# A change to a kernel

A Trainium2 kernel in raw Bass. Each change is traced through the code before it is run; then its result is given, and at the end why.

## The inputs

From the reference program:

~~~python
kernel_name = 'mk_adaln_d1_jaxref_r4_6be65d'
~~~

The reference program's inputs, by name, type and shape:

~~~text
L0_attn_x: float32 [2, 2048, 256]
L0_attn_Wq: float32 [256, 256]
L0_attn_Wk: float32 [256, 256]
L0_attn_Wv: float32 [256, 256]
L0_attn_Wo: float32 [256, 256]
L0_ffn_w1s: float32 [256, 1024]
L0_ffn_w2s: float32 [256, 1024]
L0_ffn_w3s: float32 [1024, 256]
L0_ffn_W1: float32 [8, 256, 1024]
L0_ffn_W2: float32 [8, 256, 1024]
L0_ffn_W3: float32 [8, 1024, 256]
L0_ffn_Wg: float32 [256, 8]
L0_c: float32 [2, 256]
L0_wmod: float32 [256, 1536]
~~~

## The kernel

This version passes the check below. Parts that the changes do not touch are left out, as marked.

~~~python
import concourse.bass as bass
from concourse import mybir
from contextlib import ExitStack
F32 = mybir.dt.float32
F32R = mybir.dt.float32r
BF16 = mybir.dt.bfloat16
F16 = mybir.dt.float16
I32 = mybir.dt.int32
U32 = mybir.dt.uint32
ALU = mybir.AluOpType
ACT = mybir.ActivationFunctionType
AX = mybir.AxisListType
ds = bass.ds
P = 128
B, S, D = 2, 2048, 256
T = B * S
KD = D // P
H, HD = 16, 16
F = 1024
KF = F // P
E = 8
CHUNKS = T // P
TILE = 256
SUB = TILE // P
STEPS = T // TILE
TILES_MAX = T // TILE + E
SORTED = (TILES_MAX + 1) * TILE
XROW = D + 2
EPS = 1e-5
MASKED = -1e30
RING = 3
QK_LOADS = 8
VROW = 50
VCOLS = 3 * HD + 1
PAIRS = H // 2
QUADS = H // 4
LOOPED = ((3, 15), (19, 28))
class OwnOrder:
    def __init__(self, eng, sem, passed=0):
        self.eng, self.sem, self.passed, self.n = eng, sem, passed, 0
    def __call__(self, ins):
        ins.then_inc(self.sem, 1)
        self.n += 1
    def wait(self):
        self.eng.wait_ge(self.sem, self.passed + self.n)
    def step(self, ins):
        self(ins)
        self.wait()
class Tensors:
    def __init__(self, nc, stack):
        self.nc, self.stack = nc, stack
    def sb(self, name, shape, dtype=F32):
        return self.stack.enter_context(self.nc.sbuf_tensor(name, shape, dtype))
    def ps(self, name, shape):
        return self.stack.enter_context(self.nc.psum_tensor(name, shape, F32))
    def sem(self, name):
        return self.stack.enter_context(self.nc.semaphore(name))
def rsqrt(nc, order, y, variance, v, t, g):
    n = y.shape[-1]
    order.step(nc.gpsimd.tensor_tensor(v, variance, g.eps[:, 0:n], ALU.add))
    order(nc.gpsimd.tensor_tensor(y, v, g.minus_half[:, 0:n], ALU.pow))
    order.step(nc.gpsimd.tensor_tensor(v, v, g.minus_half[:, 0:n], ALU.mult))
    order.step(nc.gpsimd.tensor_tensor(t, y, y, ALU.mult))
    order.step(nc.gpsimd.tensor_tensor(t, t, v, ALU.mult))
    order.step(nc.gpsimd.tensor_tensor(t, t, g.three_halves[:, 0:n], ALU.add))
    return nc.gpsimd.tensor_tensor(y, y, t, ALU.mult)
def apart(nc, g, cell=0):
    nc.vector.tensor_copy(g.scrap[:, cell:cell + 1], g.scrap[:, 1:2])
def apart_on_pool(nc, g, cell):
    return nc.gpsimd.tensor_tensor(g.scrap[:, cell:cell + 1], g.scrap[:, 1:2], g.scrap[:, 1:2], ALU.add)
def setup(nc, g, dram):
    with ExitStack() as stack:
# ... lines 73 to 78 left out
        zeros = g.zeros
# ... lines 80 to 83 left out
        silu_done, dve_own, pool_own, zeroed = (
            t.sem(n) for n in ("silu_done", "s_dve_own", "s_pool_own", "zeroed"))
        pad_out = g.pad_out
        with nc.Block() as block:
            @block.sync
            def _(sp):
# ... lines 90 to 101 left out
                sp.dma_start(dram["qk"].rearrange("a f t -> (a f) t")[:, 0:P].rearrange("(m p) t -> p m t", p=P),
                             zeros[:, 0:1, 0:P].broadcast_to([P, 8, P])).then_inc(pad_out, 16)
                sp.dma_start(dram["v"][0:P, :].rearrange("p (a b) -> p a b", a=2),
                             zeros[:, 0:2, 0:H * VROW // 4].rearrange("p a b -> p a b").bitcast(BF16)
# ... lines 106 to 135 left out
            @block.scalar
            def _(act):
                act.wait_ge(cond_in, 16)
                nc.scalar.activation(cond_e[:], cond[:], ACT.Exp, scale=-1.0).then_inc(act_done, 1)
                act.wait_ge(wq_in, 48)
                nc.scalar.activation(g.wqkv_hi[:, :, 0:D], wqkv[:, :, 0:D], ACT.Copy,
                                     scale=HD ** -0.5).then_inc(act_done, 1)
                nc.scalar.activation(g.wqkv_hi[:, :, D:3 * D], wqkv[:, :, D:3 * D], ACT.Copy).then_inc(act_done, 1)
            @block.vector
# ... lines 145 to 165 left out
            def _(pe):
                pe.wait_ge(silu_done, 1)
                pe.wait_ge(wmod_in, 16)
                for n in range(2 * KD):
                    for k in range(KD):
                        last = nc.tensor.matmul(col_ps[:, n * B:(n + 1) * B], wmod[:, k, n * P:(n + 1) * P],
                                                cond_silu[:, k, :], start=(k == 0), stop=(k == KD - 1))
                last.then_inc(col_done, 1)
def load_tokens(sp, g, dram, m, u):
    sp.dma_start(g.x[:, ds(m * SUB, SUB), 0:D],
                 dram["x"][ds(m * TILE, TILE), :].rearrange("(s p) d -> p s d", p=P)).then_inc(g.x_in[u], 16)
def project(nc, g, dram):
    with ExitStack() as stack:
        t = Tensors(nc, stack)
        xn = t.sb("xn", [P, 2, SUB, D])
# ... lines 181 to 186 left out
        mean_var = t.sb("mean_var", [P, 2, SUB, 2])
        newv = t.sb("newv", [P, 2, SUB])
        rstd = t.sb("rstd", [P, 2, SUB])
# ... lines 190 to 198 left out
        def steps(eng, body):
            with eng.Fori(0, STEPS // 2 - 2) as k:
                for u in range(2):
                    body(2 * k + u, u, k, None)
            for k in range(STEPS // 2 - 2, STEPS // 2):
                for u in range(2):
                    body(2 * k + u, u, k, 2 * k + u)
        def inside(n, ahead):
            return n is None or n + ahead < STEPS
        with nc.Block() as block:
# ... lines 209 to 232 left out
            def _(pool):
# ... lines 234 to 241 left out
                def find_rstd(m, u, passed):
                    order = OwnOrder(pool, s["pool_own"], passed)
                    pool.wait_ge(s["var_ready"], m + 1)
                    rsqrt(nc, order, rstd[:, u], mean_var[:, u, :, 1], newv[:, u], newt[:, u],
                          g).then_inc(s["rstd_ready"], 1)
                    return order.n
                per = 0
                for m in range(3):
                    per = find_rstd(m, m % 2, m * per)
                def body(n, u, k, last):
                    if inside(last, 3):
                        find_rstd(n + 3, 1 - u, (n + 3) * per)
                    pool.wait_ge(s["v_1"], n + 1)
                    for c in range(SUB):
                        last_ins = nc.gpsimd.tensor_tensor(
                            v_rows[:, u, c, :, 2 * HD:3 * HD], v_rest[:, c].rearrange("p (h d) -> p h d", h=H),
                            v_rows[:, u, c, :, HD:2 * HD], ALU.subtract)
                    last_ins.then_inc(s["v_split"], 1)
                steps(pool, body)
            @block.scalar
            def _(act):
                def evacuate_h(m, u, batch):
                    act.wait_ge(s["h_transposed"], m + 1)
                    for kd in range(KD):
                        sc = g.scale_a[:].rearrange("p b m -> p (b m)")[:, ds(batch * KD + kd, 1)]
                        sh = g.shift_a[:].rearrange("p b m -> p (b m)")[:, ds(batch * KD + kd, 1)]
                        nc.scalar.activation(h_t[:, u, kd], h_ps[:, kd], ACT.Identity, bias=sh, scale=sc)
                        last_ins = nc.scalar.activation(h_hi[:, u, kd], h_ps[:, kd], ACT.Identity, bias=sh, scale=sc)
                    last_ins.then_inc(s["hi_ready"], 1)
                for b in range(B):
                    act.wait_ge(s["rows_done"], b + 1)
                    nc.scalar.activation(g.gate_a[:, b, :], qk_ps[:, b, 0, 0:D], ACT.Copy)
                    nc.scalar.activation(g.shift_b[:, b, :], qk_ps[:, b, 0, D:2 * D], ACT.Copy)
# ... lines 275 to 278 left out
                def body(n, u, k, last):
                    if inside(last, 1):
                        evacuate_h(n + 1, 1 - u, (n + 1) // (STEPS // B))
                    act.wait_ge(s["qk_done"], n + 1)
                    act.wait_ge(qk_out[u], 16 * (k + 1))
                    for half in range(2):
                        last_ins = nc.scalar.activation(
                            qk[:, u, 0, 2 * half:2 * half + 2].rearrange("p m t -> p (m t)"),
                            qk_ps[:, u, half], ACT.Copy)
                    last_ins.then_inc(s["qk_hi"], 1)
                    act.wait_ge(s["v_done"], n + 1)
                    act.wait_ge(v_out[u], 16 * (k + 1))
                    nc.scalar.activation(v_rows[:, u, :, :, 0:HD], v_ps[:, u].rearrange("p c (h d) -> p c h d", h=H),
                                         ACT.Copy).then_inc(s["v_0"], 1)
                steps(act, body)
            @block.vector
            def _(dve):
                def take_stats(m, u, k, passed):
                    order = OwnOrder(dve, s["dve_own"], passed)
                    dve.wait_ge(x_in[u], 16 * (k + 1))
                    apart(nc, g)
                    for c in range(SUB):
                        order(nc.vector.bn_stats(stats[:, u, c], g.x[:, ds(m * SUB + c, 1), 0:D].rearrange("p a d -> p (a d)")))
                    order.wait()
                    apart(nc, g, cell=2)
                    for c in range(SUB):
                        last_ins = nc.vector.bn_aggr(mean_var[:, u, c], stats[:, u, c])
                    last_ins.then_inc(s["var_ready"], 1)
                    return order.n
                def normalise(m, u):
                    dve.wait_ge(s["rstd_ready"], m + 1)
                    for c in range(SUB):
                        last_ins = nc.vector.tensor_scalar(
                            xn[:, u, c], g.x[:, ds(m * SUB + c, 1), 0:D].rearrange("p a d -> p (a d)"),
                            mean_var[:, u, c, 0:1], rstd[:, u, c:c + 1], ALU.subtract, ALU.mult)
                    last_ins.then_inc(s["xn_ready"], 1)
                def rest_of_h(m, u):
                    dve.wait_ge(s["hi_ready"], m + 1)
                    nc.vector.tensor_tensor(h_lo[:, u], h_t[:, u], h_hi[:, u].bitcast(F32),
                                            ALU.subtract).then_inc(s["lo_ready"], 1)
                per = take_stats(0, 0, 0, 0)
                take_stats(1, 1, 0, per)
# ... lines 321 to 324 left out
                def body(n, u, k, last):
                    if inside(last, 1):
                        rest_of_h(n + 1, 1 - u)
                    if inside(last, 2):
                        dve.wait_ge(s["h_transposed"], n + 1)
                        normalise(n + 2, u)
                    if inside(last, 3):
                        take_stats(n + 3, 1 - u, k + 1 + u, (n + 3) * per)
                    dve.wait_ge(s["qk_hi"], n + 1)
                    for half in range(2):
                        last_ins = nc.vector.tensor_tensor(
                            qk[:, u, 1, 2 * half:2 * half + 2].rearrange("p m t -> p (m t)"), qk_ps[:, u, half],
                            qk[:, u, 0, 2 * half:2 * half + 2].rearrange("p m t -> p (m t)").bitcast(F32), ALU.subtract)
                    last_ins.then_inc(s["qk_split"], 1)
                    dve.wait_ge(s["v_0"], n + 1)
                    dve.wait_ge(s["v_split"], n + 2)
                    nc.vector.tensor_tensor(
                        v_rest[:].rearrange("p c (h d) -> p c h d", h=H),
                        v_ps[:, u].rearrange("p c (h d) -> p c h d", h=H), v_rows[:, u, :, :, 0:HD],
                        ALU.subtract).then_inc(s["v_rest_ready"], 1)
                    dve.wait_ge(s["v_rest_ready"], n + 3)
                    nc.vector.tensor_copy(v_rows[:, u, :, :, HD:2 * HD],
# ... lines 347 to 349 left out
            def _(pe):
                def transpose_h(m, u):
                    pe.wait_ge(s["xn_ready"], m + 1)
                    for kd in range(KD):
                        for c in range(SUB):
                            last_ins = nc.tensor.transpose(h_ps[:, kd, c * P:(c + 1) * P],
                                                           xn[:, u, c, kd * P:(kd + 1) * P], g.ident[:])
                    last_ins.then_inc(s["h_transposed"], 1)
                pe.wait_ge(g.wmod_rest_in, 16)
# ... lines 359 to 368 left out
                def body(n, u, k, last):
# ... lines 370 to 373 left out
                    for m in range(4):
                        products(nc, qk_ps[:, u, m // 2, (m % 2) * TILE:(m % 2 + 1) * TILE],
                                 [(g.wqkv_hi[:, kd, m * P:(m + 1) * P], g.wqkv_lo[:, kd, m * P:(m + 1) * P],
                                   h_hi[:, u, kd], h_lo[:, u, kd]) for kd in range(KD)], s["qk_done"] if m == 3 else None)
                    pe.wait_ge(s["v_rest_ready"], n + 1)
                    for c in range(SUB):
# ... lines 380 to 386 left out
def products(nc, out, operands, done):
    n = len(operands)
    for i, (l_hi, l_lo, r_hi, r_lo) in enumerate(operands):
        nc.tensor.matmul(out, l_lo, r_hi, start=(i == 0), stop=False)
        nc.tensor.matmul(out, l_hi, r_lo, start=False, stop=False)
        last = nc.tensor.matmul(out, l_hi, r_hi, start=False, stop=(i == n - 1))
    if done is not None:
        last.then_inc(done, 1)
    return last
def load_queries_and_keys(sp, g, dram, c, r):
    for part in range(4):
        rows = slice(part, P, 4)
        q = dram["qk"][part // 2, 0:D, ds(c * P + P, P)].rearrange("(h x) t -> x h t", x=2 * HD)
        k = dram["qk"][part % 2, D:2 * D, ds(c * P, 2 * P)].rearrange("(h x) t -> x h t", x=2 * HD)
        sp.dma_start(g.q_stack[rows, r].bitcast(F32), q).then_inc(g.qk_in[r], 16)
        sp.dma_start(g.k_stack[rows, r].bitcast(F32), k).then_inc(g.qk_in[r], 16)
def load_values(sp, g, dram, c, r):
    sp.dma_start(g.v_win[:, r], dram["v"][ds(c * P, 2 * P), :].rearrange("(w p) n -> p w n", p=P)
                 ).then_inc(g.v_in[r], 16)
def attend(nc, g, dram):
    with ExitStack() as stack:
        t = Tensors(nc, stack)
        q_stack, k_stack, v_win, qk_in, v_in = g.q_stack, g.k_stack, g.v_win, g.qk_in, g.v_in
        neg_max = t.sb("neg_max", [P, RING, 4])
        probs = t.sb("probs", [P, 2, 4, P])
        pt = t.sb("pt", [P, RING, 2, 4, P], F16)
        pt_prev = t.sb("pt_prev", [P, RING, 2, 4, P], F16)
        v_minus = t.sb("v_minus", [P, RING, H * VROW], BF16)
        wo_gated = t.sb("wo_gated", [P, B, KD, D])
        inverse = t.sb("inverse_sums", [P, 2, PAIRS])
        att_raw = t.sb("att_raw", [P, 2, PAIRS, HD])
        att = t.sb("att", [P, 2, PAIRS, HD])
        att_t = t.sb("att_t", [P, KD, P])
        stats = t.sb("stats2", [P, 6])
        mean_var = t.sb("mean_var2", [P, 2])
        newv = t.sb("newv2", [P, 1])
        rstd = t.sb("rstd2", [P, 1])
        newt = t.sb("newt2", [P, 1])
        xn = t.sb("xn2", [P, D])
        h = t.sb("h2", [P, RING, D])
        h_t = t.sb("h2_t", [P, KD, P])
        s_ps = t.ps("s_ps", [P, 2, 2, 512])
        pt_ps = t.ps("pt_ps", [P, 2, 512])
        o_ps = t.ps("o_ps", [P, 512])
        rows_ps = t.ps("rows_ps", [P, 512])
        h_out = [t.sem(f"h_out{r}") for r in range(RING)]
        zero_out, gates_own, wo_ready = t.sem("zero_out"), t.sem("gates_own"), t.sem("wo_ready")
        names = ("scored", "joined_ready", "max_ready", "exp_done", "p_transposed", "hi_done", "lo_done", "prev_done",
                 "pv_done", "v_minus_ready", "o_used", "att_ready", "att_transposed", "att_t_ready", "projected",
                 "x_ready", "stats_ready", "var_ready", "rstd_ready", "xn_ready", "h_ready", "h_transposed",
                 "h_t_ready", "logits_done", "logits_used", "pool_own")
        s = {n: t.sem("a_" + n) for n in names}
        last_n = QUADS * CHUNKS
        def chunks(body, eng):
            c = 0
            for first, after in LOOPED + ((CHUNKS + 3, None),):
                while c < first:
                    body(c, c % RING, c // RING, c // (CHUNKS // B))
                    c += 1
                if after is not None:
                    with eng.Fori(0, (after - first) // RING) as k:
                        for v in range(RING):
                            body(first + v + RING * k, (first + v) % RING, k + (first + v) // RING, first // (CHUNKS // B))
                    c = after
        def within(c, back=0, ahead=0):
            return not isinstance(c, int) or back <= c < CHUNKS + back - ahead
        def live(n):
            return not isinstance(n, int) or 0 <= n < last_n
        def flat(a):
            return a.rearrange("p a d -> p (a d)")
        def quad(p):
            return s_ps[:, p % 2].rearrange("p b (h w t) -> p (b h) w t", h=2, w=2)
        with nc.Block() as block:
            @block.sync
            def _(sp):
                for c in range(1, RING):
                    for u in range(2):
                        stores = 2 if c < RING - 1 else STEPS // 2 + 1
                        sp.wait_ge(g.qk_out[u], 16 * stores)
                        sp.wait_ge(g.v_out[u], 16 * stores)
# ... lines 467 to 469 left out
                def pad(name, width, c):
                    rows = dram[name].rearrange("(a s p) d -> p a s d", p=P, s=SUB)
                    sp.dma_start(rows[:, :, c], g.zeros[:, c:c + 1, 0:width].broadcast_to(
                        [P, SORTED // TILE, width])).then_inc(zero_out, 16)
                def body(c, r, turn, batch):
                    if within(c, ahead=RING):
                        sp.wait_ge(s["scored"], QUADS * (c + 1))
                        load_queries_and_keys(sp, g, dram, c + RING, r)
                    if within(c, ahead=RING - 1):
                        if not (isinstance(c, int) and c == 0):
                            sp.wait_ge(s["pv_done"], QUADS * c + 3)
                        load_values(sp, g, dram, c + RING - 1, (r + RING - 1) % RING)
                    if within(c, back=3):
                        sp.wait_ge(s["h_ready"], c - 2)
                        sp.dma_start(dram["h_rows"][ds((c - 3) * P, P), :], h[:, r, :]
                                     ).then_inc(h_out[r], 16)
                    if isinstance(c, int) and c < 2:
                        pad("h_sorted", D, c)
                    if isinstance(c, int) and CHUNKS - 3 <= c < CHUNKS - 1:
                        pad("x_sorted", XROW, c - (CHUNKS - 3))
                    if isinstance(c, int) and c == CHUNKS - 1:
                        load_weights(sp, g, dram["w1s"], dram["w2s"], dram["w3s"], g.shared_in)
                chunks(body, sp)
                for r in range(RING):
                    sp.wait_ge(h_out[r], 16 * ((CHUNKS - 1 - r) // RING + 2))
                sp.wait_ge(zero_out, 16 * 2 * SUB)
            @block.gpsimd
            def _(pool):
                for name, n in (("exp_done", 3), ("p_transposed", 2), ("lo_done", 2), ("pv_done", 3), ("o_used", 2),
                                ("att_transposed", 1), ("logits_used", 1)):
                    pool.sem_inc(s[name], n)
                for r in range(RING):
                    pool.sem_inc(h_out[r], 16)
                OWN = 8
                def select_prev(n, slot):
                    pool.wait_ge(s["lo_done"], n + 1 + 2)
                    pool.wait_ge(s["pv_done"], n + 1)
                    if not (isinstance(n, int) and n == 0):
                        pool.wait_ge(s["prev_done"], n)
                    apart_on_pool(nc, g, 6)
                    nc.gpsimd.affine_select(
                        out=pt_prev[:, slot].rearrange("p s h t -> p (s h) t"),
                        in_=pt[:, slot].rearrange("p s h t -> p (s h) t"),
                        compare_op=ALU.is_gt, fill=0.0, base=0, pattern=[[0, 8], [-1, P]],
                        channel_multiplier=1).then_inc(s["prev_done"], 1)
                def rstd_first(c):
                    order = OwnOrder(pool, s["pool_own"], OWN * (c - 2))
                    pool.wait_ge(s["var_ready"], c - 1)
                    order.step(nc.gpsimd.tensor_tensor(newv[:], mean_var[:, 1:2], g.eps[:, 0:1], ALU.add))
                    order(nc.gpsimd.tensor_tensor(rstd[:], newv[:], g.minus_half[:, 0:1], ALU.pow))
                    order.step(nc.gpsimd.tensor_tensor(newv[:], newv[:], g.minus_half[:, 0:1], ALU.mult))
                    assert order.n == 3
                def rstd_rest(c):
                    order = OwnOrder(pool, s["pool_own"], OWN * (c - 2) + 3)
                    order.step(nc.gpsimd.tensor_tensor(newt[:], rstd[:], rstd[:], ALU.mult))
                    order.step(nc.gpsimd.tensor_tensor(newt[:], newt[:], newv[:], ALU.mult))
                    order.step(nc.gpsimd.tensor_tensor(newt[:], newt[:], g.three_halves[:, 0:1], ALU.add))
                    order.step(nc.gpsimd.tensor_tensor(rstd[:], rstd[:], newt[:], ALU.mult))
                    pool.sem_inc(s["rstd_ready"], 1)
                    assert order.n == 4
                def modulate(c, r, turn, batch):
                    order = OwnOrder(pool, s["pool_own"], OWN * (c - 3) + 7)
                    pool.wait_ge(s["xn_ready"], c - 2)
                    apart_on_pool(nc, g, 4)
                    order.step(nc.gpsimd.tensor_tensor(xn[:], xn[:], g.scale_b[:, batch], ALU.mult))
                    pool.wait_ge(h_out[r], 16 * turn)
                    apart_on_pool(nc, g, 5)
                    nc.gpsimd.tensor_tensor(h[:, r], xn[:], g.shift_b[:, batch],
                                            ALU.add).then_inc(s["h_ready"], 1)
                    assert order.n == 1
                def body(c, r, turn, batch):
                    for p in range(QUADS):
                        k = QUADS * c + p
                        if live(k - 1):
                            select_prev(k - 1, (r + p + 2) % RING)
                        if p == 1 and within(c, back=3):
                            modulate(c, r, turn, (c - 3) // (CHUNKS // B) if isinstance(c, int) else batch)
                        if p == 2 and within(c, back=2):
                            rstd_first(c)
                        if p == 3 and within(c, back=2):
                            rstd_rest(c)
                chunks(body, pool)
            @block.scalar
            def _(act):
                def exps(n, p, slot):
                    act.wait_ge(s["max_ready"], n + 1)
                    act.wait_ge(s["p_transposed"], n + 1)
                    for i in range(4):
                        ins = nc.scalar.activation(probs[:, p % 2, i], quad(p)[:, i, 1],
                                                   ACT.Exp, bias=neg_max[:, slot, i:i + 1])
                    ins.then_inc(s["exp_done"], 1)
                exps(0, 0, 0)
                def body(c, r, turn, batch):
                    for p in range(QUADS):
                        k = QUADS * c + p
                        if live(k + 1):
                            exps(k + 1, p + 1, (r + p + 1) % RING)
                        if p == 1 and within(c):
                            act.wait_ge(v_in[r], 16 * (turn + 1))
                            act.wait_ge(s["pv_done"], QUADS * (c - RING + 1) + 3 if not isinstance(c, int) or c >= RING
                                        else 3)
                            nc.scalar.activation(v_minus[:, r], v_win[:, r, 1], ACT.Copy, scale=-1.0
                                                 ).then_inc(s["v_minus_ready"], 1)
                        if live(k):
                            act.wait_ge(s["p_transposed"], k + 1 + 2)
                            act.wait_ge(s["pv_done"], k + 1)
                            nc.scalar.activation(flat(pt[:, (r + p) % RING, 0]), pt_ps[:, p % 2],
                                                 ACT.Copy).then_inc(s["hi_done"], 1)
                        if p == 2 and within(c, back=3):
                            act.wait_ge(s["h_transposed"], c - 2)
                            nc.scalar.activation(h_t[:].rearrange("p k t -> p (k t)"), rows_ps[:, 0:D],
                                                 ACT.Copy).then_inc(s["h_t_ready"], 1)
                        if p == 3 and within(c, back=1):
                            act.wait_ge(s["att_transposed"], c + 1)
                            nc.scalar.activation(att_t[:].rearrange("p k t -> p (k t)"), rows_ps[:, 0:D],
                                                 ACT.Copy).then_inc(s["att_t_ready"], 1)
                chunks(body, act)
            @block.vector
            def _(dve):
                pick = g.pick[:].bitcast(U32).unsqueeze(1).broadcast_to([P, 4, P])
                def join(n, p):
                    windows = quad(p)
                    nc.vector.copy_predicated(windows[:, :, 1], pick, windows[:, :, 0]).then_inc(s["joined_ready"], 1)
                def row_max(n, p, slot):
                    dve.wait_ge(s["joined_ready"], n + 1)
                    dve.wait_ge(s["exp_done"], n + 1)
                    nc.vector.tensor_reduce(neg_max[:, slot, :], quad(p)[:, :, 1],
                                            AX.X, ALU.max, negate=True).then_inc(s["max_ready"], 1)
                def low(n, p, slot):
                    dve.wait_ge(s["hi_done"], n + 1)
                    nc.vector.tensor_tensor(flat(pt[:, slot, 1]), pt_ps[:, p % 2], flat(pt[:, slot, 0]),
                                            ALU.subtract).then_inc(s["lo_done"], 1)
                def sum_parts(c, half):
                    dve.wait_ge(s["pv_done"], QUADS * c + 2 * half + 2 + 3)
                    o = o_ps[:, 0:PAIRS * VROW].rearrange("p (h c) -> p h c", h=PAIRS)
                    nc.vector.tensor_reduce(
                        att_raw[:, half], o[:, :, 0:3 * HD].rearrange("p h (a d) -> p h d a", a=3), AX.X, ALU.add)
                    nc.vector.reciprocal(inverse[:, half], o[:, :, 3 * HD]).then_inc(s["o_used"], 1)
                def divide(c, half):
                    dve.wait_ge(s["o_used"], 2 * c + half + 1 + 2)
                    if half == 0:
                        dve.wait_ge(s["att_transposed"], c + 1)
                    nc.vector.tensor_tensor(
                        att[:, half], att_raw[:, half], inverse[:, half].unsqueeze(2).broadcast_to([P, PAIRS, HD]),
                        ALU.mult).then_inc(s["att_ready"], 1)
                def add_to_x(c):
                    x = flat(g.x[:, ds(c - 2, 1), 0:D])
                    dve.wait_ge(s["projected"], c - 1)
                    nc.vector.tensor_tensor(x, rows_ps[:, D:2 * D], x, ALU.add).then_inc(s["x_ready"], 1)
                def statistics(c):
                    dve.wait_ge(s["x_ready"], c - 1)
                    apart(nc, g)
                    nc.vector.bn_stats(stats[:], flat(g.x[:, ds(c - 2, 1), 0:D])).then_inc(s["stats_ready"], 1)
                def variance(c):
                    dve.wait_ge(s["stats_ready"], c - 1)
                    apart(nc, g, cell=2)
                    nc.vector.bn_aggr(mean_var[:], stats[:]).then_inc(s["var_ready"], 1)
                def normalise(c):
                    dve.wait_ge(s["rstd_ready"], c - 2)
                    if not (isinstance(c, int) and c == 3):
                        dve.wait_ge(s["h_ready"], c - 3)
                    nc.vector.tensor_scalar(xn[:], flat(g.x[:, ds(c - 3, 1), 0:D]), mean_var[:, 0:1], rstd[:],
                                            ALU.subtract, ALU.mult).then_inc(s["xn_ready"], 1)
                def keep_logits(c):
                    dve.wait_ge(s["logits_done"], c - 2)
                    nc.vector.tensor_copy(flat(g.logits[:, ds(c - 3, 1), :]), rows_ps[:, D:D + E]
                                          ).then_inc(s["logits_used"], 1)
                gates_order = OwnOrder(dve, gates_own)
                def bound_gate(rows, scratch):
                    order = gates_order
                    sign, size = (scratch[:, i * B * D:(i + 1) * B * D].rearrange("p (b d) -> p b d", b=B)
                                  for i in range(2))
                    order.step(nc.vector.tensor_scalar(sign, rows[:], 0.0, 2.0, ALU.is_ge, ALU.mult))
                    order.step(nc.vector.tensor_scalar(sign, sign, 1.0, None, ALU.subtract))
                    order.step(nc.vector.tensor_tensor(size, rows[:], sign, ALU.mult))
                    order.step(nc.vector.tensor_scalar(size, size, 0.25, None, ALU.max))
                    order.step(nc.vector.tensor_tensor(rows[:], size, sign, ALU.mult))
                for n in range(2):
                    dve.wait_ge(s["scored"], n + 1)
                    join(n, n)
                    row_max(n, n, n)
                bound_gate(g.gate_a, g.raw)
                for b in range(B):
                    wo_ins = nc.vector.tensor_tensor(wo_gated[:, b], g.wo[:], g.gate_a[:, b:b + 1, :].broadcast_to(
                        [P, KD, D]), ALU.mult)
                wo_ins.then_inc(wo_ready, 1)
                def body(c, r, turn, batch):
                    for p in range(QUADS):
                        k = QUADS * c + p
                        if p == 0 and within(c, back=1):
                            sum_parts(c - 1, 0)
                        if p == 2 and within(c, back=1):
                            sum_parts(c - 1, 1)
                        if live(k + 2):
                            dve.wait_ge(s["scored"], k + 3)
                        if live(k - 1):
                            low(k - 1, p + 1, (r + p + 2) % RING)
                        if p == 3 and within(c, back=3):
                            if isinstance(c, int) and c == CHUNKS + 2:
                                bound_gate(g.gate_b, probs[:].rearrange("p r i t -> p (r i t)"))
                                gates_order.step(nc.vector.tensor_tensor(g.gate_step[:], g.gate_b[:, 1, :],
                                                                         g.gate_b[:, 0, :], ALU.subtract))
                            keep_logits(c)
                        if live(k + 2):
                            join(k + 2, p)
                        if live(k + 2):
                            row_max(k + 2, p, (r + p + 2) % RING)
                        if p == 0 and within(c, back=3):
                            normalise(c)
                        if p == 0 and within(c, back=1):
                            divide(c - 1, 0)
                        if p == 1 and within(c, back=2):
                            add_to_x(c)
                            statistics(c)
                        if p == 2 and within(c, back=2):
                            variance(c)
                        if p == 2 and within(c, back=1):
                            divide(c - 1, 1)
                chunks(body, dve)
            @block.tensor
            def _(pe):
                def scores(n, p, r, turn, no_prev):
                    if p == 0:
                        pe.wait_ge(qk_in[r], 16 * QK_LOADS * (turn + 1))
                    if not (isinstance(n, int) and n < 2):
                        pe.wait_ge(s["exp_done"], n + 2)
                    for a in range(2):
                        if no_prev:
                            nc.tensor.matmul(s_ps[:, p % 2, a], g.identb[:], g.mask[:], start=True, stop=False)
                        rows = slice(a * P // 2, (a + 1) * P // 2)
                        for i in range(2):
                            ins = nc.tensor.matmul(s_ps[:, p % 2, a, i * 2 * P:(i + 1) * 2 * P],
                                                   q_stack[rows, r, 2 * p + i], k_stack[rows, r, 2 * p + i],
                                                   start=not no_prev, stop=(not no_prev or i == 1))
                    ins.then_inc(s["scored"], 1)
                def transpose_probs(n, p):
                    pe.wait_ge(s["exp_done"], n + 1 + 3)
                    pe.wait_ge(s["lo_done"], n + 1)
                    for i in range(4):
                        ins = nc.tensor.transpose(pt_ps[:, p % 2, i * P:(i + 1) * P], probs[:, p % 2, i], g.ident[:])
                    ins.then_inc(s["p_transposed"], 1)
# ... lines 711 to 731 left out
                def transpose_rows(rows, done):
                    for kd in range(KD):
                        ins = nc.tensor.transpose(rows_ps[:, kd * P:(kd + 1) * P], rows[:, kd * P:(kd + 1) * P],
                                                  g.ident[:])
                    ins.then_inc(s[done], 1)
                def multiply_rows(rows_t, w, n, done):
                    for kd in range(KD):
                        ins = nc.tensor.matmul(rows_ps[:, D:D + n], rows_t[:, kd], w(kd),
                                               start=(kd == 0), stop=(kd == KD - 1))
                    ins.then_inc(s[done], 1)
                for p in range(3):
                    scores(p, p, 0, 0, True)
                def body(c, r, turn, batch):
                    first, next_first = (isinstance(i, int) and i % (CHUNKS // B) == 0 for i in (c, c + 1))
                    for p in range(QUADS):
                        k = QUADS * c + p
                        if live(k):
                            transpose_probs(k, p)
                        if p == 3 and within(c, back=3):
                            pe.wait_ge(s["h_t_ready"], c - 2)
                            multiply_rows(h_t, lambda kd: g.wg[:, kd], E, "logits_done")
                        if live(k - 2):
                            if p < 2:
                                weigh(c - 1, k - 2, p + 2, (r + 2) % RING, (r + p + 1) % RING)
                            else:
                                weigh(c, k - 2, p - 2, r, (r + p + 1) % RING)
                        if p == 0 and within(c, back=2):
                            pe.wait_ge(s["att_t_ready"], c - 1)
                            pe.wait_ge(s["logits_used"], c - 1 if isinstance(c, int) and c < 3 else c - 2)
                            if isinstance(c, int) and c == 2:
                                pe.wait_ge(wo_ready, 1)
                            at = (c - 2) // (CHUNKS // B) if isinstance(c, int) else batch
                            multiply_rows(att_t, lambda kd: wo_gated[:, at, kd], D, "projected")
                        if p == 2 and within(c, back=3):
                            pe.wait_ge(s["h_ready"], c - 2)
                            if within(c, back=2):
                                pe.wait_ge(s["x_ready"], c - 1)
                            transpose_rows(h[:, r], "h_transposed")
                        if p == 0:
                            if live(k + 3):
                                scores(k + 3, 3, r, turn, first)
                        elif live(k + 3):
                            scores(k + 3, p - 1, (r + 1) % RING, turn + (r + 1) // RING, next_first)
                        if p == 3 and within(c, back=1):
                            pe.wait_ge(s["att_ready"], 2 * c)
                            if within(c, back=3):
                                pe.wait_ge(s["logits_used"], c - 1)
                            transpose_rows(att[:].rearrange("p a h d -> p (a h d)"), "att_transposed")
                chunks(body, pe)
def route(nc, g, dram):
    with ExitStack() as stack:
        t = Tensors(nc, stack)
        less_eight = t.sb("less_eight", [P, E])
        top = t.sb("top", [P, CHUNKS])
        onehot = t.sb("onehot", [P, CHUNKS, E])
        held = t.sb("held", [P, CHUNKS, E])
        counts = t.sb("counts", [P, CHUNKS, E])
        sums = t.sb("count_sums", [P, 2, CHUNKS // 2 + CHUNKS, E])
        whole = t.sb("whole", [P, E], I32)
# ... lines 791 to 797 left out
        with nc.Block() as block:
            @block.sync
            def _(sp):
                load_rows(sp, g, dram, "h_rows", 0)
            @block.scalar
            def _(act):
                for i in range(3):
                    act.wait_ge(g.shared_in, 48)
                    cols = slice(i * KD * F, (i + 1) * KD * F)
                    nc.scalar.activation(g.w_hi[:, 0, cols], g.raw[:, cols], ACT.Copy).then_inc(hi_done, 1)
            @block.gpsimd
            def _(pool):
# ... lines 810 to 819 left out
                for i in range(1, 3):
                    pool.wait_ge(hi_done, i + 1)
                    cols = slice(i * KD * F, (i + 1) * KD * F)
                    nc.gpsimd.tensor_tensor(g.w_lo[:, 0, cols], g.raw[:, cols], g.w_hi[:, 0, cols].bitcast(F32),
                                            ALU.subtract).then_inc(lo_done, 1)
                pool.wait_ge(lo_done, 2)
            @block.vector
            def _(dve):
                order = OwnOrder(dve, own)
                wide = [P, CHUNKS, E]
                order.step(nc.vector.tensor_reduce(top[:], g.logits[:], AX.X, ALU.max))
# ... lines 831 to 833 left out
                experts = less_eight[:].unsqueeze(1).broadcast_to(wide)
                order.step(nc.vector.tensor_tensor(held[:], onehot[:], experts, ALU.mult))
                order.step(nc.vector.tensor_reduce(top[:], held[:], AX.X, ALU.min))
                nc.vector.tensor_tensor(onehot[:], experts, top[:].unsqueeze(2).broadcast_to(wide),
                                        ALU.is_equal).then_inc(chosen, 1)
                dve.wait_ge(hi_done, 1)
                order(nc.vector.tensor_tensor(g.w_lo[:, 0, 0:KD * F], g.raw[:, 0:KD * F],
                                              g.w_hi[:, 0, 0:KD * F].bitcast(F32), ALU.subtract))
                dve.wait_ge(ranked, 1)
                flat = lambda a: a.rearrange("p c e -> p (c e)")
                order(nc.vector.tensor_copy(flat(counts[:]), count_ps[:, 0:CHUNKS * E]))
                C0, E0 = CHUNKS // 2, E // 2
                order.step(nc.vector.tensor_copy(flat(sums[:, 0, C0:]), count_ps[:, 0:CHUNKS * E]))
                now, d = 0, 1
                while d < CHUNKS:
# ... lines 849 to 864 left out
                order(nc.vector.tensor_scalar(bounds[:, 1:], tile_sums[:, at, E0:], float(STEPS), None, ALU.add))
                order.step(nc.vector.tensor_tensor(tiles[:], tile_sums[:, at, E0:], tiles[:], ALU.subtract))
                order(nc.vector.tensor_copy(g.bounds[:], bounds[:]))
                order(nc.vector.tensor_scalar(tiles[:], tiles[:], float(TILE), None, ALU.mult))
                order.step(nc.vector.tensor_tensor(sums[:, now, C0:], sums[:, now, C0:], counts[:], ALU.subtract))
                order.step(nc.vector.tensor_tensor(sums[:, now, C0:], sums[:, now, C0:],
# ... lines 871 to 877 left out
            def _(pe):
                pe.wait_ge(chosen, 1)
                pe.wait_ge(eight_ready, 2)
                flat = onehot[:].rearrange("p c e -> p (c e)")
                nc.tensor.matmul(rank_ps[:, 0:CHUNKS * E], g.before[:], flat, start=True, stop=True)
                nc.tensor.matmul(count_ps[:, 0:CHUNKS * E], g.ones[:], flat, start=True, stop=True).then_inc(ranked, 1)
def load_rows(sp, g, dram, source, at):
    sp.dma_start(g.rows[:], dram[source][ds(at, TILE), :].rearrange("(s p) d -> p s d", p=P)
                 ).then_inc(g.rows_in, 16)
def load_weights(eng, g, w1, w2, w3, done):
    for i, w in enumerate((w1, w2, w3)):
        n = w.shape[1]
        eng.dma_start(g.raw[:, i * KD * F:(i + 1) * KD * F].rearrange("p (k n) -> p k n", n=n),
                      w.rearrange("(k p) n -> p k n", p=P)).then_inc(done, 16)
PIECES = 8
PIECE = 3 * KD * F // PIECES
def experts(nc, g, dram):
    with ExitStack() as stack:
# ... lines 896 to 917 left out
        def tiles(eng, body, before=None):
# ... lines 919 to 922 left out
            def expert(e, slot, more):
                first = eng.value_load(g.bounds[0:1, ds(e, 1)], min_val=STEPS, max_val=STEPS + TILES_MAX - 1)
                end = eng.value_load(g.bounds[0:1, ds(e + 1, 1)], min_val=STEPS + 1, max_val=STEPS + TILES_MAX)
                if before:
                    before(e)
                body(first, slot, e + 1 if more else None, True, False)
                with eng.If(end > first + 1):
                    with eng.Fori(first + 1, end) as i:
                        body(i, slot, None, True, False)
# ... lines 932 to 936 left out
        def load_next_weights(pool, e):
            load_weights(pool, g, *(dram[n][ds(e, 1)].rearrange("a k n -> (a k) n") for n in ("W1", "W2", "W3")),
                         s["raw_in"])
        with nc.Block() as block:
# ... lines 941 to 962 left out
            def _(pool):
# ... lines 964 to 969 left out
                def scatter(name, index, rows, done):
                    for c in range(SUB):
                        nc.gpsimd.indirect_dma_start(
                            out=dram[name][:, :],
                            out_offset=bass.IndirectOffsetOnAxis(ap=index[:, c:c + 1], axis=0),
                            in_=rows[:, c, :], in_offset=None).then_inc(s[done], 16)
                def scatter_h(i):
                    if not (isinstance(i, int) and i == 0):
                        pool.wait_ge(s["scattered"], SUB * 16 * i)
                    pool.wait_ge(s["rows_in"], 16 * (i + 1))
                    apart_on_pool(nc, g, 2)
                    nc.gpsimd.tensor_copy(index_h[:], g.slots[:, ds(i * SUB, SUB)]).then_inc(s["index_h_ready"], 1)
                    pool.wait_ge(s["index_h_ready"], i + 1)
                    apart_on_pool(nc, g, 3)
                    scatter("h_sorted", index_h, rows, "scattered")
# ... lines 985 to 1007 left out
            @block.scalar
            def _(act):
                def evacuate_h(i):
                    act.wait_ge(s["h_transposed"], i + 1)
                    nc.scalar.activation(h_hi[:], h_ps[:], ACT.Copy).then_inc(s["h_hi_ready"], 1)
                def body(i, slot, nxt, routed, last):
                    def high(j):
                        act.wait_ge(s["mul_done"], KF * i + j + 1 + 4)
                        nc.scalar.activation(a_hi[:, j], a[:, j % 3], ACT.Copy).then_inc(s["a_hi_done"], 1)
                    for j in range(KF):
                        act.wait_ge(s["gu_done"], KF * i + j + 1)
                        act.wait_ge(s["mul_done"], KF * i + j - 1 + 4)
                        nc.scalar.activation(gelu[:, j % 2], gu_ps[:, j % 4, 0:TILE], ACT.Gelu).then_inc(s["gelu_done"], 1)
                        if j:
                            high(j - 1)
                        if nxt is not None:
                            if j == 0:
                                act.wait_ge(s["raw_in"], 48 * (nxt + 1))
                            cols = slice(j * PIECE, (j + 1) * PIECE)
                            nc.scalar.activation(g.w_hi[:, 1 - slot, cols], g.raw[:, cols],
# ... lines 1028 to 1033 left out
            def _(dve):
                def rest_of_h(i):
                    dve.wait_ge(s["h_hi_ready"], i + 1)
                    nc.vector.tensor_tensor(h_lo[:], h_ps[:], h_hi[:].bitcast(F32), ALU.subtract).then_inc(s["h_ready"], 1)
                def body(i, slot, nxt, routed, last):
                    def low(j):
                        dve.wait_ge(s["a_hi_done"], KF * i + j + 1)
                        nc.vector.tensor_tensor(a_lo[:, j], a[:, j % 3], a_hi[:, j].bitcast(F32),
                                                ALU.subtract).then_inc(s["a_ready"], 1)
                    for j in range(KF):
                        dve.wait_ge(s["gelu_done"], KF * i + j + 1)
                        dve.wait_ge(s["a_ready"], KF * i + j - 2 + 4)
                        nc.vector.tensor_tensor(a[:, j % 3], gelu[:, j % 2], gu_ps[:, j % 4, TILE:2 * TILE],
                                                ALU.mult).then_inc(s["mul_done"], 1)
                        if j:
                            low(j - 1)
# ... lines 1050 to 1085 left out
            def _(pe):
                def transpose_h(i):
                    pe.wait_ge(s["rows_in"], 16 * (i + 1))
                    for kd in range(KD):
                        for c in range(SUB):
                            ins = nc.tensor.transpose(h_ps[:, kd, c * P:(c + 1) * P], rows[:, c, kd * P:(kd + 1) * P],
                                                      g.ident[:])
                    ins.then_inc(s["h_transposed"], 1)
                def weights(slot, which, k, cols, n):
                    at = which * KD * F + k * n
                    cols = slice(at + cols.start, at + cols.stop)
                    return g.w_hi[:, slot, cols], g.w_lo[:, slot, cols]
                def body(i, slot, nxt, routed, last):
                    for j in range(KF):
                        if j == 0:
                            pe.wait_ge(s["h_ready"], i + 1)
                        pe.wait_ge(s["mul_done"], KF * i + j + 1)
                        cols = slice(j * P, (j + 1) * P)
# ... lines 1104 to 1122 left out
    def __init__(self, t):
        self.x = t.sb("x_res", [P, CHUNKS, XROW])
        self.ident = t.sb("ident", [P, P])
        self.eps = t.sb("eps", [P, SUB])
        self.minus_half = t.sb("minus_half", [P, SUB])
        self.three_halves = t.sb("three_halves", [P, SUB])
        self.logits = t.sb("logits", [P, CHUNKS, E])
        self.scrap = t.sb("scrap", [P, 8])
        self.gate_b = t.sb("gate_b", [P, B, D])
        self.raw = t.sb("w_raw", [P, 3 * KD * F])
        self.shared_in = t.sem("shared_in")
        self.gate_step = t.sb("gate_step", [P, D])
# ... lines 1135 to 1138 left out
        self.zeros = t.sb("zeros", [P, SUB, XROW])
# ... lines 1140 to 1161 left out
    def for_experts(self, t):
        self.slots = t.sb("slots", [P, CHUNKS], U32)
        self.bounds = t.sb("bounds", [P, E + 1], I32)
        self.w_hi = t.sb("w_hi", [P, 2, 3 * KD * F], F32R)
        self.w_lo = t.sb("w_lo", [P, 2, 3 * KD * F], F32R)
        self.rows = t.sb("rows", [P, SUB, D])
        self.rows_in = t.sem("rows_in")
        self.before = t.sb("before", [P, P])
        self.ones = t.sb("ones", [P, P])
def adaln_block(nc, dram, stages=9):
    for name, shape, dtype in (("qk", [2, 2 * D, T + P], F32), ("v", [T + P, H * VROW], BF16),
                               ("h_rows", [T, D], F32), ("h_sorted", [SORTED, D], F32),
                               ("x_sorted", [SORTED, XROW], F32)):
        dram[name] = nc.dram_tensor(name + "_scratch", shape, dtype, kind="Internal").ap()
# ... lines 1176 to 1187 left out
_INPUTS = {"x": "L0_attn_x", "wq": "L0_attn_Wq", "wk": "L0_attn_Wk", "wv": "L0_attn_Wv", "wo": "L0_attn_Wo",
           "w1s": "L0_ffn_w1s", "w2s": "L0_ffn_w2s", "w3s": "L0_ffn_w3s", "W1": "L0_ffn_W1", "W2": "L0_ffn_W2",
           "W3": "L0_ffn_W3", "wg": "L0_ffn_Wg", "c": "L0_c", "wmod": "L0_wmod"}
def kernel(**inputs):
# ... lines 1192 to 1197 left out
    for short, name in _INPUTS.items():
# ... lines 1199 to 1204 left out
        dram[short] = nc.dram_tensor("in_" + short, a.shape, mybir.dt.from_np(a.dtype), kind="ExternalInput").ap()
    dram["out"] = nc.dram_tensor("out_0_dram", (T + TILE, D), mybir.dt.float32, kind="ExternalOutput").ap()
# ... lines 1207 to 1210 left out
~~~

## The check

Each version is built for the chip and then run in the instruction-level simulator with its race detector on. The run must end, and the outputs must be finite and agree with the reference within bounds. A version can fail by a data race, a semaphore race, a deadlock, NaN or inf, wrong values, a read of memory that it has not written, or a refusal by the build. The simulator fills memory that was never written with NaN and refuses most reads of bytes that still belong to an earlier tile.

## Change 1, to the kernel above

~~~diff
--- before.py
+++ after.py
@@ -421,6 +421,7 @@
         mean_var = t.sb("mean_var2", [P, 2])
         newv = t.sb("newv2", [P, 1])
         rstd = t.sb("rstd2", [P, 1])
+        minus_mean = t.sb("minus_mean2", [P, 1])
         newt = t.sb("newt2", [P, 1])
         xn = t.sb("xn2", [P, D])
         h = t.sb("h2", [P, RING, D])
@@ -500,7 +501,7 @@
                     pool.sem_inc(s[name], n)
                 for r in range(RING):
                     pool.sem_inc(h_out[r], 16)
-                OWN = 8
+                OWN = 9
                 def select_prev(n, slot):
                     pool.wait_ge(s["lo_done"], n + 1 + 2)
                     pool.wait_ge(s["pv_done"], n + 1)
@@ -525,10 +526,12 @@
                     order.step(nc.gpsimd.tensor_tensor(newt[:], newt[:], newv[:], ALU.mult))
                     order.step(nc.gpsimd.tensor_tensor(newt[:], newt[:], g.three_halves[:, 0:1], ALU.add))
                     order.step(nc.gpsimd.tensor_tensor(rstd[:], rstd[:], newt[:], ALU.mult))
-                    pool.sem_inc(s["rstd_ready"], 1)
-                    assert order.n == 4
+                    order.step(nc.gpsimd.tensor_tensor(newv[:], mean_var[:, 0:1], rstd[:], ALU.mult))
+                    nc.gpsimd.tensor_tensor(minus_mean[:], g.zeros[:, 0, 0:1], newv[:], ALU.subtract
+                                            ).then_inc(s["rstd_ready"], 1)
+                    assert order.n == 5
                 def modulate(c, r, turn, batch):
-                    order = OwnOrder(pool, s["pool_own"], OWN * (c - 3) + 7)
+                    order = OwnOrder(pool, s["pool_own"], OWN * (c - 3) + 8)
                     pool.wait_ge(s["xn_ready"], c - 2)
                     apart_on_pool(nc, g, 4)
                     order.step(nc.gpsimd.tensor_tensor(xn[:], xn[:], g.scale_b[:, batch], ALU.mult))
@@ -570,6 +573,12 @@
                                         else 3)
                             nc.scalar.activation(v_minus[:, r], v_win[:, r, 1], ACT.Copy, scale=-1.0
                                                  ).then_inc(s["v_minus_ready"], 1)
+                        if p == 0 and within(c, back=3):
+                            act.wait_ge(s["rstd_ready"], c - 2)
+                            if not (isinstance(c, int) and c == 3):
+                                act.wait_ge(s["h_ready"], c - 3)
+                            nc.scalar.activation(xn[:], flat(g.x[:, ds(c - 3, 1), 0:D]), ACT.Identity,
+                                                 bias=minus_mean[:], scale=rstd[:]).then_inc(s["xn_ready"], 1)
                         if live(k):
                             act.wait_ge(s["p_transposed"], k + 1 + 2)
                             act.wait_ge(s["pv_done"], k + 1)
@@ -622,14 +631,10 @@
                     nc.vector.bn_stats(stats[:], flat(g.x[:, ds(c - 2, 1), 0:D])).then_inc(s["stats_ready"], 1)
                 def variance(c):
                     dve.wait_ge(s["stats_ready"], c - 1)
+                    if not (isinstance(c, int) and c == 2):
+                        dve.wait_ge(s["rstd_ready"], c - 2)
                     apart(nc, g, cell=2)
                     nc.vector.bn_aggr(mean_var[:], stats[:]).then_inc(s["var_ready"], 1)
-                def normalise(c):
-                    dve.wait_ge(s["rstd_ready"], c - 2)
-                    if not (isinstance(c, int) and c == 3):
-                        dve.wait_ge(s["h_ready"], c - 3)
-                    nc.vector.tensor_scalar(xn[:], flat(g.x[:, ds(c - 3, 1), 0:D]), mean_var[:, 0:1], rstd[:],
-                                            ALU.subtract, ALU.mult).then_inc(s["xn_ready"], 1)
                 def keep_logits(c):
                     dve.wait_ge(s["logits_done"], c - 2)
                     nc.vector.tensor_copy(flat(g.logits[:, ds(c - 3, 1), :]), rows_ps[:, D:D + E]
@@ -674,8 +679,6 @@
                             join(k + 2, p)
                         if live(k + 2):
                             row_max(k + 2, p, (r + p + 2) % RING)
-                        if p == 0 and within(c, back=3):
-                            normalise(c)
                         if p == 0 and within(c, back=1):
                             divide(c - 1, 0)
                         if p == 1 and within(c, back=2):
~~~

### Trace

1. The hunks, in order.
 - `attend` allocates `minus_mean2`, [P, 1] F32.
 - `OWN` goes from 8 to 9.
 - `rstd_rest` gains a counted multiply into `newv`. It also gains an uncounted subtract into `minus_mean`, which carries the `rstd_ready` increment in place of `pool.sem_inc`. Its assert becomes 5.
 - `modulate` starts from `OWN * (c - 3) + 8`.
 - The ScalarE body gains, at p == 0, waits on `rstd_ready` and `h_ready` and an Identity activation that writes `xn` and increments `xn_ready`.
 - `variance` gains a wait on `rstd_ready`, skipped for c = 2.
 - `normalise` and its call leave the VectorE body.

2. Counts of `pool_own`. Body 2 runs `rstd_first` (passed 0, waits at 1 and 3) and `rstd_rest` (passed 3, five steps, waits 4 to 8). Body 3 runs `modulate` first, at p == 1: passed 9·0+8 = 8, one step, wait 9. Then `rstd_first(3)` has passed 9·1 = 9. For a middle body, c = 16: `modulate` is passed 9·13+8 = 125 and reaches 126, and `rstd_first` is passed 9·14 = 126. At c = 33, `rstd_rest` ends at 279+8 = 287, and `modulate(34)` goes from 9·31+8 = 287 to 288. All agree. The subtract does not touch `pool_own`, so the asserts 3, 5 and 1 hold.

3. Reads after writes on GpSimd. `newv` is rewritten after the step `newt * newv` has been waited for, so the earlier value is no longer needed. The multiply reads `rstd` after its own step was waited for, and the subtract reads `newv` after the multiply's step. The Trainium skill's page "GPSIMD Engine Reference" says that consecutive instructions there are no barrier between the cores; here a wait stands between each producer and its consumer. The increment sits on the subtract itself, so `rstd_ready` = c-1 means that `minus_mean` has landed, and `rstd` before it.

4. Is `newv` overwritten by the next `rstd_first` while the subtract may still read it? The subtract of `rstd_rest(c)` is followed by `modulate(c+1)`, which waits `xn_ready` >= c-1. That increment comes from ScalarE's activation in body c+1, which waited `rstd_ready` >= c-1, the subtract's own increment. The overwrite is therefore ordered after it. After c = 33 there is no further `rstd_first`.

5. Operand `g.zeros[:, 0, 0:1]`: `zeros` is [P, SUB, XROW], so this is a [P, 1] F32 operand. The line that fills it is left out of `setup`; the printed padding DMAs use the first columns of the same tensor as zeros both there and in `pad` inside `attend`, and every printed use only reads it. All three operands of the subtract are SBUF at partition 0.

6. The new activation: input [P, 256] from `g.x`, output `xn` [P, 256], bias and scale [P, 1] in SBUF. `evacuate_h` uses the same form with Identity. The value is x·rstd + (0 - mean·rstd), which is (x - mean)·rstd. The difference is fp32 rounding only; the page on ScalarE gives the affine part a single rounding and identity a budget of 1 ULP. Could such a rounding flip an expert choice? Only at a near tie of logits, which the printed lines cannot exclude but do not suggest.

7. ScalarE's reads, by number. At c = 3 (a loop trip, so not an int) it waits `rstd_ready` >= 1, given by `rstd_rest(2)`, and `h_ready` >= 0, which passes at once. It reads chunk 0 of `g.x`, written by `add_to_x(2)`. The chain is `x_ready` 1, `stats_ready` 1, `var_ready` 1, Pool's wait `c - 1` = 1, then `rstd_ready` 1. At c = 34 it waits 32, given by `rstd_rest(33)`, and `h_ready` 31, given by `modulate(33)`. `add_to_x(c)` meanwhile writes chunk c-2, other bytes than chunk c-3.

8. Overwrites of what ScalarE reads or writes. `rstd` is rewritten by the `pow` of `rstd_first(c)`, and `minus_mean` by `rstd_rest(c)`. Both follow `modulate(c)` on Pool, whose `pool.wait_ge(s["xn_ready"], c - 2)` is met only when activation c has completed. `xn` is rewritten at c after `h_ready` >= c-3, which the last reader in `modulate(c-1)` raises on completion. The waits of the removed block thus moved over with the write.

9. `mean_var`: Pool now reads column 0 late in `rstd_rest(c-1)`. `variance(c)` waits `rstd_ready` >= c-2, which is exactly that call's increment; for c = 3 it is 1. Column 1 was read earlier in the same Pool chain. For c = 2 there is no previous reader. This wait closes the gap that removing `normalise` would leave.

10. What else hung on VectorE's removed waits? `statistics(c)` overwrites `stats` at p == 1, and `bn_aggr(c-1)` read it on the same engine. `rstd_ready` used to be waited at p == 0 between them. Is it still ordered? ScalarE and VectorE queues are strict FIFO, but that alone does not settle it: the page on VectorE warns of stale read-after-write, whereas this is write-after-read. There is a longer chain for c up to 32: `rstd_first(c-1)` waits for `bn_aggr(c-1)`, then Pool's `select_prev(4c-2)` raises `prev_done`, and `add_to_x(c)` waits `projected` from PE after `weigh` of 4c-2. The waits in `weigh` are left out, so that chain is only probable. The `apart` cells: cell 2 is covered by the new wait, cell 0 by `stats_ready`.

11. Deadlock. ScalarE at body c, p == 0, first runs `exps(4c+1)`, then waits for Pool's body c-1, p == 3. That Pool step needs `select_prev(4c-2)`, hence `low(4c-2)` on VectorE in body c-1, p == 3, hence `hi_done` from ScalarE body c-1, p == 2, already issued. VectorE there also waits `scored` >= 4c+2, from PE body c-1, p == 2, which needs `exps(4c-1)`, also issued in ScalarE body c-1, p == 2. `variance(c-1)` needs `rstd_ready` c-3 from Pool body c-2. `modulate(c-1)` needs activation c-1, one body back. Every edge points to earlier work, so no cycle closes.

12. PSUM bank of `rows_ps`. The activation touches no PSUM. `h_t` and `att_t` copies still wait `h_transposed` and `att_transposed`, and PE still waits `x_ready`, `att_t_ready` and `logits_used`. None of these ran through `normalise`.

13. Semaphores. `xn_ready` has one incrementing engine, now ScalarE; `rstd_ready` has only Pool, and successive increments are separated by `modulate`'s wait. The space growth is one [P, 1] tensor, so no sum is needed.

14. Forecast: no fault was found. The riskiest new access is Pool's late read of `mean_var[:, 0:1]` against the next `bn_aggr`, closed by `dve.wait_ge(s["rstd_ready"], c - 2)`. The remaining doubt is the `stats` overwrite of step 10 and rounding near a routing tie. The version is expected to pass.

Verdict before the run: it passes the check (chance of passing: 88 in 100).

### Result

The version failed with a data race.

~~~text
PsumBankConflict: PSUM bank conflict (core 0): PE WRITE(rows_ps) and the earlier DVE READ(rows_ps) both use PSUM bank 7, partitions 0-31, and nothing orders them: the earlier instruction is DVE instruction #990 and engine PE is only synchronized with DVE instructions through #989.
Prior Instruction I-4646 : DVE TensorCopy wait:S[a_logits_done]>=31 out=[dt.float32@logits_set+240:[[256, 128], [1, 8]]] in=[dt.float32@rows_ps_set+256:[[512, 128], [1, 8]]]  update:S[a_logits_used]++1
Current Instruction I-7659 :  PE Matmult wait:S[a_h_ready]>=32 out=[dt.float32@rows_ps_set:[[512, 128], [1, 128]]] in=[dt.float32@ident_set:[[128, 128], [1, 128]], dt.float32@h2_set+256:[[768, 128], [1, 128]]] start_tensor_calc=True stop_tensor_calc=True is_transpose=True tile_size=(128, 128) tile_position=(0, 0) 
~~~

## Trying a fix

The message names `keep_logits(33)` as the earlier read, since its wait on `logits_done` is c - 2 = 31, and the first transpose of `transpose_rows(h[:, r], "h_transposed")` at c = 34 as the write, since `h_ready` is 32. Both use the bank of `rows_ps`. Before the change, `h_ready` 32 followed `xn_ready` 32 from `normalise(34)`, queued on VectorE after `keep_logits(33)`. Moving that producer to ScalarE removed this order, which step 12 overlooked. Through c = 33, `x_ready` from `add_to_x(c)` supplies it, but at c = 34 `within(c, back=2)` is false. PE has to wait for that read: `logits_used` starts at 1 and `keep_logits(3)` to `keep_logits(33)` add 31, giving 32 = c - 2. The else branch there is the place. The p == 3 matmuls follow it; other printed writers to `rows_ps` have waits.

~~~diff
--- before.py
+++ after.py
@@ -770,4 +770,6 @@
                             if within(c, back=2):
                                 pe.wait_ge(s["x_ready"], c - 1)
+                            else:
+                                pe.wait_ge(s["logits_used"], c - 2)
                             transpose_rows(h[:, r], "h_transposed")
                         if p == 0:
~~~

The wait asks for exactly 32, reached when `keep_logits(33)` completes. That call needs only `logits_done` 31, raised by PE in body 33, so no cycle forms, and `keep_logits(34)` can increment only after later PE work. ScalarE's `h_t` copy at c = 34 is ordered through `h_transposed`. No space or count changes. The remaining risk is a second fault in the last body or rounding near a routing tie; neither is evident. Chance of passing: 93 in 100.

The patched version passed the check.

The run confirms the wait at c = 34; the patched version was not run on a chip. It cures the fault: 32 is exactly the count wanted, and the move to ScalarE stays. Only the overlap of that transpose with `keep_logits(33)` goes. "That call needs only `logits_done` 31" holds for its own wait: in VectorE's queue `variance(33)`, with `rstd_ready` 31, comes first. No second place needs mending in the printed lines.

## Why change 1 failed

The PSUM page gives the deciding rule: engines need order by bank and quadrant, though columns 0-127 and 256-263 are disjoint. `normalise`'s place in VectorE's queue protected them. ScalarE's activation leads back only to `variance(33)`, at p == 2, before the read at p == 3. By that page an overlap on a chip raises `PSUM_COLLISION` and can corrupt the read; whether the two overlap in time there was not run.

The trace in hindsight. Step 12 went wrong: "None of these ran through `normalise`". `h_transposed`, which it lists, did: PE raises it after `h_ready`, and that came through `xn_ready` from `normalise`. The step listed some of PE's direct waits, left out `h_ready`, and treated them as in force in every body. It never ran the last one, where `h_ready` stands alone before the transpose. Following it back through `modulate` and `xn_ready` to its producer would have shown the VectorE link that the change moves to ScalarE.

Step 10's doubt about `stats` concerns lines that the patched version keeps, and it drew no report there. The counts in steps 2 and 7 hold on recount.

To carry over. When an instruction that raises a semaphore moves to another engine, list what its old engine had issued before it. Then check, in every loop body and above all in the first and last ones, where guarded waits drop out, that each downstream access which conflicts with one of those, by its bytes or by its PSUM bank and quadrant, is still ordered after it.
